# First version of a hand-synchronised gated SSM block with a top-2 mixture of experts, five engine streams over eight PSUM banks

A Trainium2 kernel in raw Bass, reviewed for correctness before it was run.

## The reference

~~~python
import numpy as np
import jax
import jax.numpy as jnp
def _softmax(x, axis=-1):
    return jax.nn.softmax(x, axis=axis)
def _gelu(x):
    return jax.nn.gelu(x, approximate=True)
def _silu(x):
    return jax.nn.silu(x)
def _sigmoid(x):
    return jax.nn.sigmoid(x)
def _layernorm(x, axis=-1, eps=1e-05):
    m = jnp.mean(x, axis=axis, keepdims=True)
    v = jnp.var(x, axis=axis, keepdims=True)
    return (x - m) / jnp.sqrt(v + eps)
def _scatter_add(tgt, idx, src, axis=0):
    return tgt.at[idx].add(src)
def _segment_sum(src, seg, n):
    return jax.ops.segment_sum(src, seg, n)
kernel_name = 'mk_flamingo_gated_d1_seqx_r8_c3305a'
def setup_inputs(seed: int=0):
    np.random.seed(seed)
    _w = jnp.asarray
    def _rec_inputs():
        import jax
        import jax.numpy as jnp
        _rk = jax.random.key(seed)
        x = 4.136e-05 + 0.9999 * jax.random.normal(jax.random.fold_in(_rk, 1), (4, 256, 256), jnp.float32)
        _lenS = 256 - jax.random.randint(jax.random.fold_in(_rk, 7), (4,), 0, max(1, 256 // 4) + 1, jnp.int32)
        _lenS2 = 256 - jax.random.randint(jax.random.fold_in(_rk, 8), (4,), 0, max(1, 256 // 4) + 1, jnp.int32)
        _ctx_1024P = jax.random.normal(jax.random.fold_in(_rk, 11), (4, 16, 128), jnp.float32)
        _ctx_1024c = jax.random.dirichlet(jax.random.fold_in(_rk, 511), 0.3 * jnp.ones((16,), jnp.float32), (4, 256))
        _ctx_1024t = jnp.einsum('bsk,bkd->bsd', _ctx_1024c, _ctx_1024P)
        _ctx_1024t = _ctx_1024t * jax.lax.rsqrt(jnp.mean(jnp.square(_ctx_1024t)) + 1e-12) * 0.953939
        ctx_1024 = -0.000292821 + 1.00034 * (_ctx_1024t + 0.3 * jax.random.normal(jax.random.fold_in(_rk, 611), (4, 256, 128), jnp.float32))
        _g = jax.random.normal(jax.random.fold_in(_rk, 9001), (2, 1), jnp.float32)
        _g = jnp.sign(_g) * jnp.maximum(jnp.abs(_g), 1.0) + (_g == 0) * 1.0
        g_xattn = _g[0]
        g_ffn = _g[1]
        return (x, ctx_1024, g_xattn, g_ffn)
    x, ctx_1024, g_xattn, g_ffn = _rec_inputs()
    def _L0_xattn_setup():
        import jax, jax.numpy as jnp
        import numpy as np
        import math
        B, L, DM = (2, 256, 128)
        DS, DC, EXP = (16, 4, 2)
        DI = EXP * DM
        DR = math.ceil(DM / 16)
        DT_MIN, DT_MAX, DT_FLOOR = (0.001, 0.1, 0.0001)
        def _ssm_forward(hidden_states, z, in_proj_w, conv_w, conv_b, x_proj_w, dt_proj_w, dt_proj_b, A_log, D):
            b = hidden_states.shape[0]
            x = jnp.einsum('ed,bld->bel', in_proj_w, hidden_states)
            xp = jnp.pad(x, ((0, 0), (0, 0), (DC - 1, 0)))
            xc = jax.lax.conv_general_dilated(xp, conv_w[:, None, :], window_strides=(1,), padding='VALID', dimension_numbers=('NCH', 'OIH', 'NCH'), feature_group_count=DI)
            u = jax.nn.silu(xc + conv_b[None, :, None])
            x_dbl = jnp.einsum('ke,bel->bkl', x_proj_w, u)
            dt_lo = x_dbl[:, :DR]
            Bm = x_dbl[:, DR:DR + DS]
            Cm = x_dbl[:, DR + DS:]
            delta = jax.nn.softplus(jnp.einsum('er,brl->bel', dt_proj_w, dt_lo) + dt_proj_b[None, :, None])
            A = -jnp.exp(A_log)
            def step(state, xs):
                d_t, B_t, C_t, u_t = xs
                dA = jnp.exp(d_t[..., None] * A)
                state = state * dA + (d_t * u_t)[..., None] * B_t[:, None, :]
                y_t = jnp.einsum('ben,bn->be', state, C_t)
                return (state, y_t)
            xs = (jnp.moveaxis(delta, -1, 0), jnp.moveaxis(Bm, -1, 0), jnp.moveaxis(Cm, -1, 0), jnp.moveaxis(u, -1, 0))
            state0 = jnp.zeros((b, DI, DS), delta.dtype)
            _, ys = jax.lax.scan(step, state0, xs)
            y = jnp.moveaxis(ys, 0, -1)
            y = y + D[None, :, None] * u
            y = y * jax.nn.silu(z)
            return jnp.swapaxes(y, 1, 2)
        key = jax.random.key(seed)
        ks = jax.random.split(key, 8)
        hidden_states = jax.random.normal(ks[0], (B, L, DM), jnp.float32)
        z = jax.random.normal(ks[1], (B, DI, L), jnp.float32)
        in_proj_w = jax.random.normal(ks[2], (DI, DM), jnp.float32) * DM ** (-0.5)
        conv_w = jax.random.normal(ks[3], (DI, DC), jnp.float32) * DC ** (-0.5)
        conv_b = jnp.zeros((DI,), jnp.float32)
        x_proj_w = jax.random.normal(ks[4], (DR + 2 * DS, DI), jnp.float32) * DI ** (-0.5)
        dt_std = DR ** (-0.5)
        dt_proj_w = jax.random.uniform(ks[5], (DI, DR), jnp.float32, -dt_std, dt_std)
        dt = jnp.exp(jax.random.uniform(ks[6], (DI,), jnp.float32) * (math.log(DT_MAX) - math.log(DT_MIN)) + math.log(DT_MIN))
        dt = jnp.clip(dt, DT_FLOOR)
        dt_proj_b = dt + jnp.log(-jnp.expm1(-dt))
        A_log = jnp.log(jnp.broadcast_to(jnp.arange(1, DS + 1, dtype=jnp.float32), (DI, DS)))
        D = jnp.ones((DI,), jnp.float32)
        return dict(hidden_states=hidden_states, z=z, in_proj_w=in_proj_w, conv_w=conv_w, conv_b=conv_b, x_proj_w=x_proj_w, dt_proj_w=dt_proj_w, dt_proj_b=dt_proj_b, A_log=A_log, D=D)
    _L0_xattn_all = _L0_xattn_setup()
    _L0_xattn_in = {k: v for k, v in _L0_xattn_all.items() if k in ('in_proj_w', 'conv_w', 'conv_b', 'x_proj_w', 'dt_proj_w', 'dt_proj_b', 'A_log', 'D')}
    del _L0_xattn_all
    def _L0_ffn_setup():
        import jax, jax.numpy as jnp
        import numpy as np
        N, S, D = (8, 256, 256)
        O = 256
        E = 8
        K = 2
        key = jax.random.key(seed)
        ks = jax.random.split(key, 5)
        scale_in = 1.0 / np.sqrt(D)
        x = jax.random.normal(ks[0], (N, S, D), dtype=jnp.float32)
        gate_w = jax.random.uniform(ks[1], (D, E), dtype=jnp.float32, minval=-scale_in, maxval=scale_in)
        gate_b = jax.random.uniform(ks[2], (E,), dtype=jnp.float32, minval=-scale_in, maxval=scale_in)
        expert_w = jax.random.uniform(ks[3], (E, D, O), dtype=jnp.float32, minval=-scale_in, maxval=scale_in)
        expert_b = jax.random.uniform(ks[4], (E, O), dtype=jnp.float32, minval=-scale_in, maxval=scale_in)
        return {'x': x, 'gate_w': gate_w, 'gate_b': gate_b, 'expert_w': expert_w, 'expert_b': expert_b}
    _L0_ffn_all = _L0_ffn_setup()
    _L0_ffn_in = {k: v for k, v in _L0_ffn_all.items() if k in ('gate_w', 'gate_b', 'expert_w', 'expert_b')}
    del _L0_ffn_all
    return {'x': x, 'ctx_1024': ctx_1024, 'g_xattn': g_xattn, 'g_ffn': g_ffn, 'L0_xattn_in_proj_w': _L0_xattn_in['in_proj_w'], 'L0_xattn_conv_w': _L0_xattn_in['conv_w'], 'L0_xattn_conv_b': _L0_xattn_in['conv_b'], 'L0_xattn_x_proj_w': _L0_xattn_in['x_proj_w'], 'L0_xattn_dt_proj_w': _L0_xattn_in['dt_proj_w'], 'L0_xattn_dt_proj_b': _L0_xattn_in['dt_proj_b'], 'L0_xattn_A_log': _L0_xattn_in['A_log'], 'L0_xattn_D': _L0_xattn_in['D'], 'L0_ffn_gate_w': _L0_ffn_in['gate_w'], 'L0_ffn_gate_b': _L0_ffn_in['gate_b'], 'L0_ffn_expert_w': _L0_ffn_in['expert_w'], 'L0_ffn_expert_b': _L0_ffn_in['expert_b']}
def reference(x, ctx_1024, g_xattn, g_ffn, L0_xattn_in_proj_w, L0_xattn_conv_w, L0_xattn_conv_b, L0_xattn_x_proj_w, L0_xattn_dt_proj_w, L0_xattn_dt_proj_b, L0_xattn_A_log, L0_xattn_D, L0_ffn_gate_w, L0_ffn_gate_b, L0_ffn_expert_w, L0_ffn_expert_b):
    import jax
    import jax.numpy as jnp
    def _L0_xattn_ref(hidden_states, z, in_proj_w, conv_w, conv_b, x_proj_w, dt_proj_w, dt_proj_b, A_log, D):
        import jax, jax.numpy as jnp
        import numpy as np
        import math
        B, L, DM = (2, 256, 128)
        DS, DC, EXP = (16, 4, 2)
        DI = EXP * DM
        DR = math.ceil(DM / 16)
        DT_MIN, DT_MAX, DT_FLOOR = (0.001, 0.1, 0.0001)
        def _ssm_forward(hidden_states, z, in_proj_w, conv_w, conv_b, x_proj_w, dt_proj_w, dt_proj_b, A_log, D):
            b = hidden_states.shape[0]
            x = jnp.einsum('ed,bld->bel', in_proj_w, hidden_states)
            xp = jnp.pad(x, ((0, 0), (0, 0), (DC - 1, 0)))
            xc = jax.lax.conv_general_dilated(xp, conv_w[:, None, :], window_strides=(1,), padding='VALID', dimension_numbers=('NCH', 'OIH', 'NCH'), feature_group_count=DI)
            u = jax.nn.silu(xc + conv_b[None, :, None])
            x_dbl = jnp.einsum('ke,bel->bkl', x_proj_w, u)
            dt_lo = x_dbl[:, :DR]
            Bm = x_dbl[:, DR:DR + DS]
            Cm = x_dbl[:, DR + DS:]
            delta = jax.nn.softplus(jnp.einsum('er,brl->bel', dt_proj_w, dt_lo) + dt_proj_b[None, :, None])
            A = -jnp.exp(A_log)
            def step(state, xs):
                d_t, B_t, C_t, u_t = xs
                dA = jnp.exp(d_t[..., None] * A)
                state = state * dA + (d_t * u_t)[..., None] * B_t[:, None, :]
                y_t = jnp.einsum('ben,bn->be', state, C_t)
                return (state, y_t)
            xs = (jnp.moveaxis(delta, -1, 0), jnp.moveaxis(Bm, -1, 0), jnp.moveaxis(Cm, -1, 0), jnp.moveaxis(u, -1, 0))
            state0 = jnp.zeros((b, DI, DS), delta.dtype)
            _, ys = jax.lax.scan(step, state0, xs)
            y = jnp.moveaxis(ys, 0, -1)
            y = y + D[None, :, None] * u
            y = y * jax.nn.silu(z)
            return jnp.swapaxes(y, 1, 2)
        return _ssm_forward(hidden_states, z, in_proj_w, conv_w, conv_b, x_proj_w, dt_proj_w, dt_proj_b, A_log, D)
    def _L0_ffn_ref(x, gate_w, gate_b, expert_w, expert_b):
        import jax, jax.numpy as jnp
        import numpy as np
        N, S, D = (8, 256, 256)
        O = 256
        E = 8
        K = 2
        gate_logits = jnp.einsum('nsd,de->nse', x, gate_w) + gate_b
        _, top_idx = jax.lax.top_k(gate_logits, K)
        all_out = jax.nn.relu(jnp.einsum('nsd,edo->nseo', x, expert_w) + expert_b)
        sel = jnp.take_along_axis(all_out, top_idx[..., None], axis=2)
        return sel.mean(axis=2)
    x = x + jnp.tanh(g_xattn[0]) * _L0_xattn_ref(ctx_1024, _layernorm(x, axis=-1), L0_xattn_in_proj_w, L0_xattn_conv_w, L0_xattn_conv_b, L0_xattn_x_proj_w, L0_xattn_dt_proj_w, L0_xattn_dt_proj_b, L0_xattn_A_log, L0_xattn_D)
    x = x + jnp.tanh(g_ffn[0]) * _L0_ffn_ref(_layernorm(x, axis=-1), L0_ffn_gate_w, L0_ffn_gate_b, L0_ffn_expert_w, L0_ffn_expert_b)
    return x
_drawn_inputs = setup_inputs
def setup_inputs(seed=0):
    import zlib
    import numpy as np
    out = dict(_drawn_inputs(seed))
    spreads = {'L0_xattn_conv_b': (0.0, 0.1), 'L0_xattn_D': (1.0, 0.2)}
    factors = {'L0_xattn_dt_proj_w': 3.029, 'L0_ffn_expert_b': 3.653}
    for name, (base, spread) in spreads.items():
        noise = np.random.default_rng([zlib.crc32(name.encode()), seed]).standard_normal(out[name].shape)
        drawn = base * np.exp(spread * noise) if base else spread * noise
        out[name] = jnp.asarray(drawn.astype(out[name].dtype))
    for name, factor in factors.items():
        out[name] = (out[name] * factor).astype(out[name].dtype)
    return out
~~~

## The kernel

A first version; none has passed the check yet.

The kernel computes the whole layer in one launch: in-projection, causal convolution, selective scan, gated residual, layer norm, and a dense evaluation of eight experts masked to the top two. The scan runs once per state index over two spans of 512 columns, with decay factors from ScalarE, scans on VectorE, products on GpSimd and the state sum accumulated by TensorE in PSUM. Span 0's gating and expert work is threaded into span 1's scan loop. Two PSUM work banks rotate through a single ordered list of items, with `work_ready` counting fills and `work_free` counting releases.

~~~python
from contextlib import ExitStack
import concourse.bass as bass
from concourse import mybir
F32 = mybir.dt.float32
BF16 = mybir.dt.bfloat16
U32 = mybir.dt.uint32
ALU = mybir.AluOpType
ACT = mybir.ActivationFunctionType
P = 128
NB = 4
L = 256
DC = 4
DI = 256
DM = 128
NS = 16
DR = 8
NE = 8
H = DI // P
SPANS = 2
BS = NB // SPANS
W = BS * L
TS = W // P
XD = DR + 2 * NS
PARTS = 3
EPS = 1e-5
RESET = 3.0e38
A_LEAST = 1e-36
COLS = {}
_at = 0
for _name, _n in (("conv_w", H * DC), ("conv_b", H), ("dt_b", H), ("a_log", H * NS), ("d", H), ("g", 2),
                  ("gate_b", NE), ("gate_w", 2 * NE), ("iota", NE), ("power", TS * 2)):
    COLS[_name] = slice(_at, _at + _n)
    _at += _n
NCOLS = _at
def flamingo_block(nc, ctxt, inpt, xpt, dtwt, vecs, ident_in, pick_in, x_in, ew_in, eb_in, out):
    es = ExitStack()
    with es:
        def sb(name, shape, dt=F32):
            return es.enter_context(nc.sbuf_tensor(name, shape, dt))
        def sem(name):
            return es.enter_context(nc.semaphore(name))
        ctx = sb("ctx", [P, SPANS, W])
        w_in = sb("w_in", [P, DI])
        w_xp = sb("w_xp", [P, H, XD])
        w_dt = sb("w_dt", [DR, DI])
        vec = sb("vec", [P, NCOLS])
        ident = sb("ident", [P, P])
        pick = sb("pick", [PARTS * 32, 32], BF16)
        xs = sb("xs", [P, NB * 2, L])
        ew = sb("ew", [P, 2, NE * DI])
        eb = sb("eb", [P, NE * DI // P])
        spread = sb("spread", [PARTS * 32, 32, P], BF16)
        a_neg = sb("a_neg", [P, H * NS])
        a_exp = sb("a_exp", [P, H * NS])
        tanh_g = sb("tanh_g", [P, 2])
        half_tanh = sb("half_tanh", [P, 1])
        gate_z = sb("gate_z", [P, NB, 2, L])
        stats = sb("stats", [P, NB * 2, 6])
        moments = sb("moments", [P, NB * 2, 2])
        rstd = sb("rstd", [P, NB * 2])
        var_eps = sb("var_eps", [P, NB * 2])
        neg_mean_rstd = sb("neg_mean_rstd", [P, NB * 2])
        ebp = sb("ebp", [P, PARTS, NE * DI // P], BF16)
        eb_rest = sb("eb_rest", [P, NE * DI // P])
        eb_rows = sb("eb_rows", [PARTS, NE * DI], BF16)
        ones = sb("ones", [PARTS, P], BF16)
        conv = sb("conv", [P, SPANS, H, W])
        u = sb("u", [P, SPANS, H, W])
        dt_lo = sb("dt_lo", [DR, SPANS, W])
        bc_parts = sb("bc_parts", [PARTS * 32, SPANS, W], BF16)
        bc_rest = sb("bc_rest", [32, W])
        bc_mid = sb("bc_mid", [32, W], BF16)
        sp_abs = sb("sp_abs", [P, H, W])
        sp_relu = sb("sp_relu", [P, H, W])
        sp_exp = sb("sp_exp", [P, H, W])
        sp_ln = sb("sp_ln", [P, H, W])
        sp_rest = sb("sp_rest", [P, H, W])
        delta = sb("delta", [P, SPANS, H, W])
        du = sb("du", [P, SPANS, H, W])
        dbu = sb("dbu", [P, 2, H, W])
        state = sb("state", [P, 2, H, W])
        c_rows = sb("c_rows", [P, 2, W])
        sc_out = sb("sc_out", [P, 3, H, W])
        yz = sb("yz", [P, H, W])
        x1 = sb("x1", [P, NB * 2, L])
        stats2 = sb("stats2", [P, NB * 2, 6])
        moments2 = sb("moments2", [P, NB * 2, 2])
        var_eps2 = sb("var_eps2", [P, NB * 2])
        rstd2 = sb("rstd2", [P, NB * 2])
        xn = sb("xn", [P, NB * 2, L])
        xnt = sb("xnt", [P, NB * 2, 2, P])
        logits = sb("logits", [P, NB * 2, NE])
        top = sb("top", [P, NB * 2, 8])
        top_at = sb("top_at", [P, NB * 2, 8], U32)
        top_f = sb("top_f", [P, NB * 2, 8])
        mask0 = sb("mask0", [P, NB * 2, NE])
        mask1 = sb("mask1", [P, NB * 2, NE])
        mask = sb("mask", [P, NB * 2, NE])
        relus = sb("relus", [P, 2, 4, 2 * DI])
        res = sb("res", [P, NB * 2, L])
        banks = [es.enter_context(nc.psum_tensor(f"bank{i}", [P, 512], F32)) for i in range(8)]
        da = banks[0:2]
        ysum = banks[2:4]
        b_bank, c_bank = banks[4], banks[5]
        work = banks[6:8]
        ld_ctx = [sem(f"ld_ctx{q}") for q in range(SPANS)]
        ld_w = sem("ld_w")
        ld_vec = sem("ld_vec")
        ld_pick = sem("ld_pick")
        ld_x = sem("ld_x")
        ld_eb = sem("ld_eb")
        ld_ew = sem("ld_ew")
        eb_moved = sem("eb_moved")
        stored = sem("stored")
        spread_made = sem("spread_made")
        ones_made = sem("ones_made")
        eb_split = sem("eb_split")
        z_vars = sem("z_vars")
        z_rstd = sem("z_rstd")
        z_bias = sem("z_bias")
        z_gated = sem("z_gated")
        tanh_done = sem("tanh_done")
        a_exped = sem("a_exped")
        a_made = sem("a_made")
        tap_done = sem("tap_done")
        conv_done = sem("conv_done")
        u_done = sem("u_done")
        dt_copied = sem("dt_copied")
        rest_made = sem("rest_made")
        parts_act = sem("parts_act")
        parts_made = sem("parts_made")
        sp_in = sem("sp_in")
        sp_exped = sem("sp_exped")
        sp_lned = sem("sp_lned")
        delta_done = sem("delta_done")
        work_ready = sem("work_ready")
        work_free = [sem(f"work_free{s}") for s in range(2)]
        b_ready, b_used = sem("b_ready"), sem("b_used")
        c_ready, c_copied = sem("c_ready"), sem("c_copied")
        da_ready = sem("da_ready")
        scanned = sem("scanned")
        scaled = sem("scaled")
        summed = sem("summed")
        y_read = sem("y_read")
        yz_done = sem("yz_done")
        x1_vars = sem("x1_vars")
        x1_rstd = sem("x1_rstd")
        xn_done = sem("xn_done")
        xnt_done = sem("xnt_done")
        masks_done = sem("masks_done")
        relu_done = sem("relu_done")
        res_done = sem("res_done")
        dve_step = sem("dve_step")
        pool_step = sem("pool_step")
        act_step = sem("act_step")
        def v(name, i=None):
            s = vec[:, COLS[name]]
            return s if i is None else s[:, i:i + 1]
        items = []
        for q in range(SPANS):
            items += [("in", q, h) for h in range(H)]
        for q in range(SPANS):
            items += [("xd", q, 0)]
            items += [("dt", q, h) for h in range(H)]
        for q in range(SPANS):
            items += [("yt", q, b) for b in range(BS)]
            items += [("xt", q, b) for b in range(BS)]
            items += [("gate", q, 0)]
            items += [("moe", q, k) for k in range(TS * 4)]
        order = {item: k for k, item in enumerate(items)}
        def bank_of(*item):
            return work[order[item] % 2]
        def open_item(pe, *item):
            k = order[item]
            if k >= 2:
                pe.wait_ge(work_free[k % 2], k // 2)
            return work[k % 2]
        def await_item(eng, *item):
            eng.wait_ge(work_ready, order[item] + 1)
            return work[order[item] % 2]
        def free_of(*item):
            return work_free[order[item] % 2]
        FIRST = 7
        def moe_units(n):
            if n < FIRST:
                return range(0)
            per = TS * 4 / (NS - FIRST)
            return range(int(round((n - FIRST) * per)), int(round((n - FIRST + 1) * per)))
        block = es.enter_context(nc.Block())
        @block.sync
        def _(sp):
            sp.dma_start(w_in[:], inpt).then_inc(ld_w, 16)
            sp.dma_start(ctx[:, 0, :], ctxt[:, 0:W]).then_inc(ld_ctx[0], 16)
            sp.dma_start(ctx[:, 1, :], ctxt[:, W:2 * W]).then_inc(ld_ctx[1], 16)
            sp.dma_start(w_xp[:], xpt.rearrange("(h p) k -> p h k", p=P)).then_inc(ld_w, 16)
            sp.dma_start(w_dt[:], dtwt).then_inc(ld_w, 16)
            sp.dma_start(ident[:], ident_in).then_inc(ld_w, 16)
            sp.dma_start(ew[:], ew_in).then_inc(ld_ew, 16)
            sp.wait_ge(eb_split, 5)
            for part in range(PARTS):
                sp.dma_start(eb_rows[part:part + 1, :], ebp[:, part, :]).then_inc(eb_moved, 16)
            for t in range(NB * 2):
                sp.wait_ge(res_done, t + 1)
                sp.dma_start(out[t // 2, (t % 2) * P:(t % 2 + 1) * P, :], res[:, t, :]).then_inc(stored, 16)
            sp.wait_ge(stored, 16 * NB * 2)
        @block.gpsimd
        def _(pool):
            nc.gpsimd.memset(ones[:], 1.0).then_inc(ones_made, 1)
            pool.wait_ge(ld_pick, 16)
            nc.gpsimd.tensor_copy(spread[:], pick[:].rearrange("p (r a) -> p r a", a=1).broadcast_to(
                [PARTS * 32, 32, P])).then_inc(spread_made, 1)
            pool.wait_ge(ld_eb, 16)
            nc.gpsimd.tensor_copy(ebp[:, 0, :], eb[:]).then_inc(eb_split, 1)
            pool.wait_ge(eb_split, 1)
            nc.gpsimd.tensor_tensor(eb_rest[:], eb[:], ebp[:, 0, :], ALU.subtract).then_inc(eb_split, 1)
            pool.wait_ge(eb_split, 2)
            nc.gpsimd.tensor_copy(ebp[:, 1, :], eb_rest[:]).then_inc(eb_split, 1)
            pool.wait_ge(eb_split, 3)
            nc.gpsimd.tensor_tensor(eb[:], eb_rest[:], ebp[:, 1, :], ALU.subtract).then_inc(eb_split, 1)
            pool.wait_ge(eb_split, 4)
            nc.gpsimd.tensor_copy(ebp[:, 2, :], eb[:]).then_inc(eb_split, 1)
            pool.wait_ge(ld_vec, 16)
            pool.wait_ge(z_vars, 1)
            nc.gpsimd.tensor_tensor(rstd[:], var_eps[:], v("power"), ALU.pow).then_inc(z_rstd, 1)
            def power(q):
                tiles = slice(q * TS, (q + 1) * TS)
                pool.wait_ge(x1_vars, q + 1)
                nc.gpsimd.tensor_tensor(rstd2[:, tiles], var_eps2[:, tiles], v("power")[:, 0:TS],
                                        ALU.pow).then_inc(x1_rstd, 1)
            for i in range(SPANS * NS):
                pool.wait_ge(scanned, 2 * i + 2)
                pool.wait_ge(c_copied, i + 1)
                if i >= 3:
                    pool.wait_ge(summed, i - 2)
                c_wide = c_rows[:, i % 2, :].rearrange("p (a w) -> p a w", a=1).broadcast_to([P, H, W])
                nc.gpsimd.tensor_tensor(sc_out[:, i % 3], state[:, i % 2], c_wide, ALU.mult).then_inc(scaled, 1)
                if i == NS + 3:
                    power(0)
            power(1)
        @block.scalar
        def _(act):
            act.dma_start(vec[:], vecs).then_inc(ld_vec, 16)
            act.dma_start(pick[:], pick_in).then_inc(ld_pick, 16)
            act.dma_start(xs[:], x_in.rearrange("b (t p) l -> p (b t) l", p=P)).then_inc(ld_x, 16)
            act.dma_start(eb[:], eb_in.rearrange("e (a c) -> (e a) c", c=NE * DI // P)).then_inc(ld_eb, 16)
            act.wait_ge(ld_vec, 16)
            nc.scalar.activation(tanh_g[:], v("g"), ACT.Tanh).then_inc(tanh_done, 1)
            for q in range(SPANS):
                for h in range(H):
                    ps = await_item(act, "in", q, h)
                    nc.scalar.activation(conv[:, q, h, :], ps[:], ACT.Identity, bias=v("conv_b", h),
                                         scale=v("conv_w", h * DC + DC - 1)).then_inc(tap_done, 1)
                for h in range(H):
                    act.wait_ge(conv_done, 2 * q + h + 1)
                    nc.scalar.activation(u[:, q, h, :], conv[:, q, h, :], ACT.Silu).then_inc(u_done, 1)
            act.wait_ge(z_bias, 1)
            for t in range(NB * 2):
                nc.scalar.activation(gate_z[:, t // 2, t % 2, :], xs[:, t, :], ACT.Silu, scale=rstd[:, t:t + 1],
                                     bias=neg_mean_rstd[:, t:t + 1]).then_inc(z_gated, 1)
            nc.scalar.activation(a_exp[:], v("a_log"), ACT.Exp).then_inc(a_exped, 1)
            def softplus(q):
                act.wait_ge(rest_made, q + 1)
                nc.scalar.activation(bc_parts[32:64, q, :], bc_rest[:], ACT.Copy).then_inc(parts_act, 1)
                for h in range(H):
                    k = 2 * q + h
                    ps = await_item(act, "dt", q, h)
                    if q:
                        act.wait_ge(delta_done, q)
                    nc.scalar.activation(sp_abs[:, h, :], ps[:], ACT.Abs, bias=v("dt_b", h)).then_inc(act_step, 1)
                    nc.scalar.activation(sp_relu[:, h, :], ps[:], ACT.Relu, bias=v("dt_b", h)).then_inc(
                        free_of("dt", q, h), 1)
                    act.wait_ge(act_step, k + 1)
                    nc.scalar.activation(sp_exp[:, h, :], sp_abs[:, h, :], ACT.Exp, scale=-1.0).then_inc(sp_exped, 1)
                for h in range(H):
                    act.wait_ge(sp_exped, 2 * q + h + 1)
                    nc.scalar.activation(sp_ln[:, h, :], sp_exp[:, h, :], ACT.Ln, bias=1.0).then_inc(sp_lned, 1)
            def relu_unit(q, k):
                tile, pair = q * TS + k // 4, k % 4
                if pair == 0 and tile >= 2:
                    act.wait_ge(res_done, tile - 1)
                ps = await_item(act, "moe", q, k)
                act.wait_ge(masks_done, q + 1)
                for j in range(2):
                    e = 2 * pair + j
                    ins = nc.scalar.activation(relus[:, tile % 2, pair, j * DI:(j + 1) * DI],
                                               ps[:, j * DI:(j + 1) * DI], ACT.Relu, scale=mask[:, tile, e:e + 1])
                    if j == 0:
                        ins.then_inc(relu_done, 1)
                    else:
                        ins.then_inc(free_of("moe", q, k), 1)
            def copy_xnt(q):
                for b in range(BS):
                    ps = await_item(act, "xt", q, b)
                    t = q * TS + 2 * b
                    nc.scalar.activation(xnt[:, t:t + 2], ps[:].rearrange("p (t k c) -> p t k c", t=2, k=2),
                                         ACT.Copy).then_inc(xnt_done, 1)
            softplus(0)
            softplus(1)
            for q in range(SPANS):
                for n in range(NS):
                    i = q * NS + n
                    if n == 0:
                        act.wait_ge(delta_done, q + 1)
                        act.wait_ge(a_made, 1)
                    for h in range(H):
                        if i >= 1:
                            act.wait_ge(scanned, 2 * (i - 1) + h + 1)
                        nc.scalar.activation(da[h][:], delta[:, q, h, :], ACT.Exp,
                                             scale=a_neg[:, h * NS + n:h * NS + n + 1]).then_inc(da_ready, 1)
                    act.wait_ge(c_ready, i + 1)
                    if i >= 2:
                        act.wait_ge(scaled, i - 1)
                    nc.scalar.activation(c_rows[:, i % 2, :], c_bank[:], ACT.Copy).then_inc(c_copied, 1)
                    if q == 1:
                        if n == 5:
                            copy_xnt(0)
                        for k in moe_units(n):
                            relu_unit(0, k)
            copy_xnt(1)
            for k in range(TS * 4):
                relu_unit(1, k)
        @block.vector
        def _(dve):
            steps = [0]
            def link(ins):
                steps[0] += 1
                ins.then_inc(dve_step, 1)
                dve.wait_ge(dve_step, steps[0])
            dve.wait_ge(ld_x, 16)
            for t in range(NB * 2):
                last = nc.vector.bn_stats(stats[:, t, :], xs[:, t, :])
            link(last)
            for t in range(NB * 2):
                last = nc.vector.bn_aggr(moments[:, t, :], stats[:, t, :])
            link(last)
            nc.vector.tensor_scalar(var_eps[:], moments[:, :, 1], EPS, None, ALU.add).then_inc(z_vars, 1)
            def convolve(q):
                for h in range(H):
                    dve.wait_ge(tap_done, 2 * q + h + 1)
                    ps = bank_of("in", q, h)[:].rearrange("p (b l) -> p b l", b=BS)
                    acc = conv[:, q, h, :].rearrange("p (b l) -> p b l", b=BS)
                    for lag in range(1, DC):
                        if lag < DC - 1:
                            link(nc.vector.scalar_tensor_tensor(
                                out=acc[:, :, lag:], in0=ps[:, :, :L - lag],
                                scalar=v("conv_w", h * DC + DC - 1 - lag), in1=acc[:, :, lag:], op0=ALU.mult,
                                op1=ALU.add))
                        else:
                            nc.vector.scalar_tensor_tensor(
                                out=acc[:, :, lag:], in0=ps[:, :, :L - lag],
                                scalar=v("conv_w", h * DC + DC - 1 - lag), in1=acc[:, :, lag:], op0=ALU.mult,
                                op1=ALU.add).then_inc(conv_done, 1)
                    dve.wait_ge(conv_done, 2 * q + h + 1)
                    dve.sem_inc(free_of("in", q, h), 1)
            convolve(0)
            convolve(1)
            dve.wait_ge(z_rstd, 1)
            nc.vector.scalar_tensor_tensor(out=neg_mean_rstd[:], in0=moments[:, :, 0], scalar=-1.0, in1=rstd[:],
                                           op0=ALU.mult, op1=ALU.mult).then_inc(z_bias, 1)
            dve.wait_ge(a_exped, 1)
            nc.vector.tensor_scalar(a_neg[:], a_exp[:], A_LEAST, -1.0, ALU.max, ALU.mult).then_inc(a_made, 1)
            def split_bc(q):
                ps = await_item(dve, "xd", q, 0)
                nc.vector.tensor_copy(dt_lo[:, q, :], ps[2 * NS:2 * NS + DR, :]).then_inc(dt_copied, 1)
                if q:
                    dve.wait_ge(parts_act, q)
                link(nc.vector.tensor_copy(bc_parts[0:32, q, :], ps[0:32, :]))
                nc.vector.tensor_tensor(bc_rest[:], ps[0:32, :], bc_parts[0:32, q, :], ALU.subtract).then_inc(
                    rest_made, 1)
                dve.wait_ge(rest_made, q + 1)
                link(nc.vector.tensor_copy(bc_mid[:], bc_rest[:]))
                nc.vector.tensor_tensor(bc_parts[64:96, q, :], bc_rest[:], bc_mid[:], ALU.subtract).then_inc(
                    parts_made, 1)
                dve.wait_ge(parts_made, q + 1)
                dve.sem_inc(free_of("xd", q, 0), 1)
            def finish_delta(q):
                for h in range(H):
                    dve.wait_ge(sp_exped, 2 * q + h + 1)
                    link(nc.vector.tensor_scalar(sp_rest[:, h, :], sp_exp[:, h, :], 1.0, -1.0, ALU.add, ALU.add))
                    link(nc.vector.tensor_tensor(sp_rest[:, h, :], sp_exp[:, h, :], sp_rest[:, h, :], ALU.subtract))
                for h in range(H):
                    dve.wait_ge(sp_lned, 2 * q + h + 1)
                    link(nc.vector.tensor_tensor(sp_rest[:, h, :], sp_ln[:, h, :], sp_rest[:, h, :], ALU.add))
                    link(nc.vector.tensor_tensor(delta[:, q, h, :], sp_relu[:, h, :], sp_rest[:, h, :], ALU.add))
                dve.wait_ge(u_done, 2 * q + 2)
                link(nc.vector.tensor_tensor(du[:, q], delta[:, q], u[:, q], ALU.mult))
                first = delta[:, q].rearrange("p h (b l) -> p h b l", b=BS)[:, :, :, 0]
                nc.vector.memset(first, RESET).then_inc(delta_done, 1)
            split_bc(0)
            split_bc(1)
            finish_delta(0)
            finish_delta(1)
            dve.wait_ge(tanh_done, 1)
            link(nc.vector.tensor_scalar(half_tanh[:], tanh_g[:, 1:2], 0.5, None, ALU.mult))
            def make_dbu(i):
                q = i // NS
                dve.wait_ge(b_ready, i + 1)
                if i >= 2:
                    dve.wait_ge(scanned, 2 * (i - 1))
                b_wide = b_bank[:].rearrange("p (a w) -> p a w", a=1).broadcast_to([P, H, W])
                nc.vector.tensor_tensor(dbu[:, i % 2], b_wide, du[:, q], ALU.mult).then_inc(b_used, 1)
            def scan(i):
                for h in range(H):
                    dve.wait_ge(b_used, i + 1)
                    dve.wait_ge(da_ready, 2 * i + h + 1)
                    if i >= 2:
                        dve.wait_ge(scaled, i - 1)
                    nc.vector.tensor_tensor_scan(state[:, i % 2, h, :], da[h][:], dbu[:, i % 2, h, :], 0.0,
                                                 ALU.mult, ALU.add).then_inc(scanned, 1)
            def gate_y(q):
                dve.wait_ge(summed, (q + 1) * NS)
                for h in range(H):
                    link(nc.vector.scalar_tensor_tensor(out=conv[:, q, h, :], in0=u[:, q, h, :], scalar=v("d", h),
                                                        in1=ysum[h][:], op0=ALU.mult, op1=ALU.add))
                dve.sem_inc(y_read, 1)
                dve.wait_ge(z_gated, NB * 2)
                for h in range(H):
                    nc.vector.tensor_tensor(yz[:, h, :].rearrange("p (b l) -> p b l", b=BS),
                                            conv[:, q, h, :].rearrange("p (b l) -> p b l", b=BS),
                                            gate_z[:, q * BS:(q + 1) * BS, h, :], ALU.mult).then_inc(yz_done, 1)
            def residual(q):
                for b in range(BS):
                    ps = await_item(dve, "yt", q, b)
                    t = q * TS + 2 * b
                    nc.vector.scalar_tensor_tensor(out=x1[:, t:t + 2, :], in0=ps[:].rearrange("p (t c) -> p t c", t=2),
                                                   scalar=tanh_g[:, 0:1], in1=xs[:, t:t + 2, :], op0=ALU.mult,
                                                   op1=ALU.add).then_inc(free_of("yt", q, b), 1)
                for b in range(BS):
                    k = order[("yt", q, b)]
                    dve.wait_ge(work_free[k % 2], k // 2 + 1)
                for t in range(q * TS, (q + 1) * TS):
                    last = nc.vector.bn_stats(stats2[:, t, :], x1[:, t, :])
                link(last)
                for t in range(q * TS, (q + 1) * TS):
                    last = nc.vector.bn_aggr(moments2[:, t, :], stats2[:, t, :])
                link(last)
                tiles = slice(q * TS, (q + 1) * TS)
                nc.vector.tensor_scalar(var_eps2[:, tiles], moments2[:, tiles, 1], EPS, None, ALU.add).then_inc(
                    x1_vars, 1)
            def normalize(q):
                dve.wait_ge(x1_rstd, q + 1)
                for t in range(q * TS, (q + 1) * TS):
                    nc.vector.tensor_scalar(xn[:, t, :], x1[:, t, :], moments2[:, t, 0:1], rstd2[:, t:t + 1],
                                            ALU.subtract, ALU.mult).then_inc(xn_done, 1)
            def choose(q):
                tiles = slice(q * TS, (q + 1) * TS)
                ps = await_item(dve, "gate", q, 0)
                gate_b = v("gate_b").rearrange("p (a e) -> p a e", a=1).broadcast_to([P, TS, NE])
                link(nc.vector.tensor_tensor(logits[:, tiles, :], ps[:, 0:TS * NE].rearrange("p (t e) -> p t e", t=TS),
                                             gate_b, ALU.add))
                dve.sem_inc(free_of("gate", q, 0), 1)
                for t in range(q * TS, (q + 1) * TS):
                    last = nc.vector.max(top[:, t, :], logits[:, t, :])
                link(last)
                for t in range(q * TS, (q + 1) * TS):
                    last = nc.vector.max_index(top_at[:, t, :], top[:, t, :], logits[:, t, :])
                link(last)
                link(nc.vector.tensor_copy(top_f[:, tiles, 0:2], top_at[:, tiles, 0:2]))
                iota = v("iota").rearrange("p (a e) -> p a e", a=1).broadcast_to([P, TS, NE])
                for m, place in ((mask0, 0), (mask1, 1)):
                    last = nc.vector.tensor_tensor(m[:, tiles, :], iota,
                                                   top_f[:, tiles, place:place + 1].broadcast_to([P, TS, NE]),
                                                   ALU.is_equal)
                link(last)
                nc.vector.tensor_tensor(mask[:, tiles, :], mask0[:, tiles, :], mask1[:, tiles, :],
                                        ALU.add).then_inc(masks_done, 1)
            def finish_tile(t):
                s = t % 2
                k = order[("moe", t // TS, (t % TS) * 4 + 3)]
                dve.wait_ge(work_free[k % 2], k // 2 + 1)
                dve.wait_ge(work_free[(k - 1) % 2], (k - 1) // 2 + 1)
                dve.wait_ge(relu_done, 4 * t + 4)
                for a, b in ((0, 1), (2, 3)):
                    last = nc.vector.tensor_tensor(relus[:, s, a], relus[:, s, a], relus[:, s, b], ALU.add)
                link(last)
                link(nc.vector.tensor_tensor(relus[:, s, 0], relus[:, s, 0], relus[:, s, 2], ALU.add))
                nc.vector.tensor_tensor(relus[:, s, 1, 0:DI], relus[:, s, 0, 0:DI], relus[:, s, 0, DI:], ALU.add).then_inc(
                    dve_step, 1)
                steps[0] += 1
                dve.wait_ge(dve_step, steps[0])
                nc.vector.scalar_tensor_tensor(out=res[:, t, :], in0=relus[:, s, 1, 0:DI], scalar=half_tanh[:, 0:1],
                                               in1=x1[:, t, :], op0=ALU.mult, op1=ALU.add).then_inc(res_done, 1)
            make_dbu(0)
            for i in range(SPANS * NS):
                if i + 1 < SPANS * NS:
                    make_dbu(i + 1)
                scan(i)
                n = i - NS
                if n == 1:
                    gate_y(0)
                if n == 2:
                    residual(0)
                if n == 4:
                    normalize(0)
                if n == 6:
                    choose(0)
                if n >= 0:
                    for t in range(TS):
                        if 4 * t + 3 in moe_units(n - 1):
                            finish_tile(t)
            for t in range(TS):
                if 4 * t + 3 in moe_units(NS - 1):
                    finish_tile(t)
            gate_y(1)
            residual(1)
            normalize(1)
            choose(1)
            for t in range(TS, 2 * TS):
                finish_tile(t)
        @block.tensor
        def _(pe):
            pe.wait_ge(ld_w, 64)
            for q in range(SPANS):
                pe.wait_ge(ld_ctx[q], 16)
                for h in range(H):
                    ps = open_item(pe, "in", q, h)
                    nc.tensor.matmul(ps[:], w_in[:, h * P:(h + 1) * P], ctx[:, q, :], start=True,
                                     stop=True).then_inc(work_ready, 1)
            for q in range(SPANS):
                pe.wait_ge(u_done, 2 * q + 2)
                ps = open_item(pe, "xd", q, 0)
                for h in range(H):
                    ins = nc.tensor.matmul(ps[0:XD, :], w_xp[:, h, :], u[:, q, h, :], start=(h == 0),
                                           stop=(h == H - 1))
                ins.then_inc(work_ready, 1)
                pe.wait_ge(dt_copied, q + 1)
                for h in range(H):
                    ps = open_item(pe, "dt", q, h)
                    nc.tensor.matmul(ps[:], w_dt[:, h * P:(h + 1) * P], dt_lo[:, q, :], start=True,
                                     stop=True).then_inc(work_ready, 1)
            def spread_bc(i):
                q, n = i // NS, i % NS
                if i == 0:
                    pe.wait_ge(spread_made, 1)
                if n == 0:
                    pe.wait_ge(parts_made, q + 1)
                    pe.wait_ge(parts_act, q + 1)
                if i >= 1:
                    pe.wait_ge(b_used, i)
                nc.tensor.matmul(b_bank[:], spread[:, n, :], bc_parts[:, q, :], start=True, stop=True).then_inc(
                    b_ready, 1)
                if i >= 1:
                    pe.wait_ge(c_copied, i)
                nc.tensor.matmul(c_bank[:], spread[:, NS + n, :], bc_parts[:, q, :], start=True, stop=True).then_inc(
                    c_ready, 1)
            def sum_states(i):
                q, n = i // NS, i % NS
                pe.wait_ge(scaled, i + 1)
                if n == 0 and q:
                    pe.wait_ge(y_read, q)
                for h in range(H):
                    ins = nc.tensor.matmul(ysum[h][:], ident[:], sc_out[:, i % 3, h, :], start=(n == 0),
                                           stop=(n == NS - 1))
                ins.then_inc(summed, 1)
            def turn_y(q):
                pe.wait_ge(yz_done, 2 * q + 2)
                for b in range(BS):
                    ps = open_item(pe, "yt", q, b)
                    for t in range(2):
                        for h in range(H):
                            at = b * L + t * P
                            ins = nc.tensor.transpose(ps[:, (t * 2 + h) * P:(t * 2 + h + 1) * P],
                                                      yz[:, h, at:at + P], ident[:])
                    ins.then_inc(work_ready, 1)
            def turn_xn(q):
                for b in range(BS):
                    pe.wait_ge(xn_done, q * TS + 2 * b + 2)
                    ps = open_item(pe, "xt", q, b)
                    for t in range(2):
                        for k in range(2):
                            ins = nc.tensor.transpose(ps[:, (t * 2 + k) * P:(t * 2 + k + 1) * P],
                                                      xn[:, q * TS + 2 * b + t, k * P:(k + 1) * P], ident[:])
                    ins.then_inc(work_ready, 1)
            def gates(q):
                pe.wait_ge(xnt_done, BS * (q + 1))
                ps = open_item(pe, "gate", q, 0)
                gate_w = v("gate_w").rearrange("p (k e) -> p k e", k=2)
                for t in range(TS):
                    for k in range(2):
                        ins = nc.tensor.matmul(ps[:, t * NE:(t + 1) * NE], xnt[:, q * TS + t, k, :], gate_w[:, k, :],
                                               start=(k == 0), stop=(k == 1))
                ins.then_inc(work_ready, 1)
            def expert_pair(q, k):
                t, pair = q * TS + k // 4, k % 4
                cols = slice(pair * 2 * DI, (pair + 1) * 2 * DI)
                if k == 0 and q == 0:
                    pe.wait_ge(ld_ew, 16)
                    pe.wait_ge(eb_moved, 16 * PARTS)
                    pe.wait_ge(ones_made, 1)
                ps = open_item(pe, "moe", q, k)
                nc.tensor.matmul(ps[:], ones[:], eb_rows[:, cols], start=True, stop=False)
                for c in range(2):
                    ins = nc.tensor.matmul(ps[:], xnt[:, t, c, :], ew[:, c, cols], start=False, stop=(c == 1))
                ins.then_inc(work_ready, 1)
            spread_bc(0)
            for i in range(SPANS * NS):
                if i + 1 < SPANS * NS:
                    spread_bc(i + 1)
                if i >= 1:
                    sum_states(i - 1)
                n = i - NS
                if n == 2:
                    turn_y(0)
                if n == 5:
                    turn_xn(0)
                if n == 6:
                    gates(0)
                if n >= 0:
                    for k in moe_units(n):
                        expert_pair(0, k)
            sum_states(SPANS * NS - 1)
            turn_y(1)
            turn_xn(1)
            gates(1)
            for k in range(TS * 4):
                expert_pair(1, k)
def kernel(x, ctx_1024, g_xattn, g_ffn, L0_xattn_in_proj_w, L0_xattn_conv_w, L0_xattn_conv_b, L0_xattn_x_proj_w,
           L0_xattn_dt_proj_w, L0_xattn_dt_proj_b, L0_xattn_A_log, L0_xattn_D, L0_ffn_gate_w, L0_ffn_gate_b,
           L0_ffn_expert_w, L0_ffn_expert_b):
    import numpy as np
    import ml_dtypes
    import concourse.bacc as bacc
    from concourse.bass_utils import run_bass_kernel_spmd
    def halves(a):
        a = np.asarray(a).reshape(H, P, -1)
        return a.transpose(1, 0, 2).reshape(P, -1)
    def rows(a):
        return np.broadcast_to(np.asarray(a).reshape(1, -1), (P, np.asarray(a).size))
    vecs = np.concatenate([
        halves(L0_xattn_conv_w), halves(L0_xattn_conv_b), halves(L0_xattn_dt_proj_b), halves(L0_xattn_A_log),
        halves(L0_xattn_D), rows(g_xattn), rows(g_ffn), rows(L0_ffn_gate_b), halves(L0_ffn_gate_w),
        rows(np.arange(NE, dtype=np.float32)), rows(np.full(TS * 2, -0.5, np.float32))], axis=1)
    pick = np.tile(np.eye(32, dtype=ml_dtypes.bfloat16), (PARTS, 1))
    xp = np.asarray(L0_xattn_x_proj_w)
    arrays = {
        "ctxt": np.asarray(ctx_1024).transpose(2, 0, 1).reshape(DM, NB * L),
        "inpt": np.asarray(L0_xattn_in_proj_w).T,
        "xpt": np.concatenate([xp[DR:], xp[:DR]], axis=0).T,
        "dtwt": np.asarray(L0_xattn_dt_proj_w).T,
        "vecs": vecs,
        "ident_in": np.eye(P, dtype=np.float32),
        "pick_in": pick,
        "x_in": np.asarray(x),
        "ew_in": np.asarray(L0_ffn_expert_w).reshape(NE, 2, P, DI).transpose(2, 1, 0, 3).reshape(P, 2, NE * DI),
        "eb_in": np.asarray(L0_ffn_expert_b),
    }
    arrays = {k: np.ascontiguousarray(a) for k, a in arrays.items()}
    nc = bacc.Bacc("TRN2", target_bir_lowering=False, num_devices=1)
    aps = {k: nc.dram_tensor(k, a.shape, mybir.dt.from_np(a.dtype), kind="ExternalInput").ap()
           for k, a in arrays.items()}
    out = nc.dram_tensor("out", (NB, L, DI), F32, kind="ExternalOutput").ap()
    flamingo_block(nc, **aps, out=out)
    return run_bass_kernel_spmd(nc, [arrays], core_ids=[0]).results[0]["out"]
~~~

## The check

The check is the build for the chip, then a run in the instruction-level simulator with its race detector on. The run must end, and the outputs must be finite and agree with the reference within bounds. The ways it can end:

A. it passes
B. a data race: two accesses to the same memory (SBUF, PSUM or DRAM) that nothing orders, a PSUM bank conflict among them
C. a semaphore race: a wait that different increments can meet, or an increment or clear that is not ordered with a wait and can change what the wait sees
D. deadlock or hang: instructions wait on each other for ever, whether the build finds the cycle, the simulator stops, or the run times out
E. NaN or inf turns up in an output or on the way
F. wrong values: finite, but they differ from the reference by more than the check allows
G. a read of memory that was never written or still holds another tile's data, or an access out of bounds
H. the build refuses the kernel: no space, an operand or instruction that the hardware rules do not allow, or a check of the builder such as low-precision accumulation
I. the chip stops the program with an error

## The review, before the run

**Work-bank ring (least trust).** `items` numbers every use of banks 6 and 7. `in` is 0–3, `xd`/`dt` are 4–9, `yt` of span 0 is 10–11, `xt` is 12–13, `gate` is 14, and `moe` is 15–30. TensorE opens them in that order, and `pe.wait_ge(work_free[k % 2], k // 2)` needs every earlier item of that slot to have been released once.

Releases, kind by kind:
- `in`: `dve.sem_inc(free_of("in", q, h), 1)`, one each.
- `xd`: `dve.sem_inc(free_of("xd", q, 0), 1)`.
- `dt`: the Relu's `then_inc(free_of("dt", q, h), 1)`.
- `yt`: the `scalar_tensor_tensor` in `residual`.
- `gate`: `choose`. `moe`: the second Relu of `relu_unit`.
- `xt`: the only reader is `copy_xnt`, whose activation ends `ACT.Copy).then_inc(xnt_done, 1)`. No line anywhere names `free_of("xt", ...)`.

Slot 0 before item 14 holds items 0, 2, 4, 6, 8, 10 and 12. Six are released and item 12 is not. In `gates(0)` the wait on `xnt_done` passes at 2. Then `open_item(pe, "gate", 0, 0)` waits for `work_free[0] >= 7` while the count stands at 6. The next release on that slot comes from item 14 itself, in `choose(0)`, which waits for `work_ready >= 15`. TensorE and VectorE therefore wait on each other, and the other engines run dry behind them. Slot 1 has the same gap at item 13, which item 15 would meet. `xnt_done` does order the data, but it does not advance the counter that the ring waits on.

**Is that point reached?** Items 4–9 open with release counts 2, 2, 3, 3, 4, 4, all supplied. `softplus(1)` waits for `delta_done >= 1`, and `finish_delta(0)` gives it without needing span 1's `dt` items. In the scan, `make_dbu(i + 1)` needs `b_ready = i + 2`. TensorE issues that B matmul after `b_used = i + 1`, before it waits on `c_copied`. `gate_y(0)` supplies `y_read` before `sum_states(16)` needs it. `yt` opens at 5 and 5, `xt` at 6 and 6, all met. `power(0)` runs after Pool trip 19, before `normalize(0)` in trip 20. Execution reaches `gates(0)` in trip 22.

**Races up to there.**
- `da[h]` is rewritten only after `scanned` covers the previous trip.
- `dbu`, `state` and `c_rows` have two slots, each guarded two trips back. `sc_out` has three, guarded by `summed >= i - 2`.
- `bc_rest` is rewritten after `parts_act >= 1`. The `sp_*` buffers are rewritten after `delta_done`.
- VectorE dependent pairs are linked through `dve_step` or through a wait on the semaphore that the first instruction increments, since program order alone does not make such a read safe, as the Trainium skill's page "VectorE: DVE Perf Modes" says.
- Each `work_free` slot is incremented by different engines, but TensorE's open of the next item orders those increments.

**Space and operands.** SBUF use is about 204,140 bytes per partition against roughly 208 KiB usable on the "SBUF — State Buffer" page. PSUM is exactly eight banks. Partition starts of the compute operands are 0, 32 and 64. GpSimd touches no PSUM. The DMA from `ebp[:, part, :]` (128×16) to a 1×2048 row relies on equal element counts only, a small build risk.

**Numerics.** The convolution taps match the lags. The B/C/dt order in `xpt` matches the row slices. Three bf16 parts restore B and C closely. `RESET` drives the decay to zero at each batch start: `exp` of a hugely negative or -inf argument is 0. The `log1p` correction is sound. `gate_z` uses x's rows as channels, as the reference does. All 96 rows of `bc_parts` are written before the spread matmul.

Chances: A 1%, B 2%, C 1%, D 90%, E 1%, F 1%, G 1%, H 3%, I 0%.

Forecast: D

## The result

The version produced NaN or inf.

~~~text
NonfiniteError: dt.float32@delta_set:[[2048, 128], [1, 512]]_scaled_and_biased has 256 nonfinite elements, 0.390625%
~~~

## The repair

A later version passed the same check. Against the failing version:

~~~diff
--- before.py
+++ after.py
@@ -23,8 +23,8 @@
 XD = DR + 2 * NS
 PARTS = 3
 EPS = 1e-5
-RESET = 3.0e38
-A_LEAST = 1e-36
+RESET = 1.0e30
+A_LEAST = 1e-27
 COLS = {}
 _at = 0
 for _name, _n in (("conv_w", H * DC), ("conv_b", H), ("dt_b", H), ("a_log", H * NS), ("d", H), ("g", 2),
@@ -146,7 +146,6 @@
         x1_vars = sem("x1_vars")
         x1_rstd = sem("x1_rstd")
         xn_done = sem("xn_done")
-        xnt_done = sem("xnt_done")
         masks_done = sem("masks_done")
         relu_done = sem("relu_done")
         res_done = sem("res_done")
@@ -178,6 +177,9 @@
         def await_item(eng, *item):
             eng.wait_ge(work_ready, order[item] + 1)
             return work[order[item] % 2]
+        def await_read(eng, *item):
+            k = order[item]
+            eng.wait_ge(work_free[k % 2], k // 2 + 1)
         def free_of(*item):
             return work_free[order[item] % 2]
         FIRST = 7
@@ -293,7 +295,7 @@
                     ps = await_item(act, "xt", q, b)
                     t = q * TS + 2 * b
                     nc.scalar.activation(xnt[:, t:t + 2], ps[:].rearrange("p (t k c) -> p t k c", t=2, k=2),
-                                         ACT.Copy).then_inc(xnt_done, 1)
+                                         ACT.Copy).then_inc(free_of("xt", q, b), 1)
             softplus(0)
             softplus(1)
             for q in range(SPANS):
@@ -426,8 +428,7 @@
                                                    scalar=tanh_g[:, 0:1], in1=xs[:, t:t + 2, :], op0=ALU.mult,
                                                    op1=ALU.add).then_inc(free_of("yt", q, b), 1)
                 for b in range(BS):
-                    k = order[("yt", q, b)]
-                    dve.wait_ge(work_free[k % 2], k // 2 + 1)
+                    await_read(dve, "yt", q, b)
                 for t in range(q * TS, (q + 1) * TS):
                     last = nc.vector.bn_stats(stats2[:, t, :], x1[:, t, :])
                 link(last)
@@ -466,9 +467,8 @@
                                         ALU.add).then_inc(masks_done, 1)
             def finish_tile(t):
                 s = t % 2
-                k = order[("moe", t // TS, (t % TS) * 4 + 3)]
-                dve.wait_ge(work_free[k % 2], k // 2 + 1)
-                dve.wait_ge(work_free[(k - 1) % 2], (k - 1) // 2 + 1)
+                for pair in (2, 3):
+                    await_read(dve, "moe", t // TS, (t % TS) * 4 + pair)
                 dve.wait_ge(relu_done, 4 * t + 4)
                 for a, b in ((0, 1), (2, 3)):
                     last = nc.vector.tensor_tensor(relus[:, s, a], relus[:, s, a], relus[:, s, b], ALU.add)
@@ -572,7 +572,8 @@
                                                       xn[:, q * TS + 2 * b + t, k * P:(k + 1) * P], ident[:])
                     ins.then_inc(work_ready, 1)
             def gates(q):
-                pe.wait_ge(xnt_done, BS * (q + 1))
+                for b in range(BS):
+                    await_read(pe, "xt", q, b)
                 ps = open_item(pe, "gate", q, 0)
                 gate_w = v("gate_w").rearrange("p (k e) -> p k e", k=2)
                 for t in range(TS):
~~~

## Which parts matter

Each of these was run through the same check:

- only the part of the repair at lines 26 to 27 (from `RESET = 3.0e38`) of the failing version: deadlocked ("DeadlockException: Deadlock detected! / simulate(): machine quiescent with 41 timeline(s) still parked — deadlock: /   core 0 I-1075: parked on SemWait { wait: SyncWait { sync_type: semaphore, id: 131, ant_name: Some("work_ready"), wait_mode: sem_ge_imm, wait_value: Some(15), wait_reg: None }, receive_overhead_ns: 7 }")
- only the part of the repair at lines 181 to 181 (from `def free_of(*item):`) of the failing version: produced NaN or inf, as before
- only the part of the repair at lines 296 to 296 (from `ACT.Copy).then_inc(xnt_done, 1)`) of the failing version: produced NaN or inf, as before
- the repair without its part at lines 26 to 27 (from `RESET = 3.0e38`) of the failing version: produced NaN or inf, as before
- the repair without its part at lines 149 to 149 (from `xnt_done = sem("xnt_done")`) of the failing version: passed the check
- the repair without its part at lines 429 to 430 (from `k = order[("yt", q, b)]`) of the failing version: passed the check

## Why

**The fault.** Two lines meet in one instruction. `RESET = 3.0e38` is written by `nc.vector.memset(first, RESET)` into the first column of each batch in `delta`. The scan loop on ScalarE then reads `delta[:, q, h, :]` with `ACT.Exp` and `scale=a_neg[:, h * NS + n:h * NS + n + 1]`. The activation multiplies by the scale before it takes the exponential, and in the reset columns that product does not fit in fp32 from n = 1 on.

**The arithmetic.** The reference sets `A_log` to the log of 1 to 16, the same for every channel, and the second `setup_inputs` leaves it alone. So `a_neg` is about -(n + 1) on every partition.
- Trip i = 0 (n = 0): 3.0e38 × -1 = -3.0e38. This is finite, since fp32 ends near 3.4e38.
- Trip i = 1 (n = 1): 3.0e38 × -2 = -6.0e38. This overflows to -inf.

**The message.** The pattern `[[2048, 128], [1, 512]]` matches one `[:, q, h, :]` slice of `delta`: its row is 2 × 2 × 512 = 2048 elements. The slice has 128 × 512 = 65536 elements. A span holds two batches, so it has two reset columns: 2 × 128 = 256 elements, which is 0.390625%. The suffix `_scaled_and_biased` names the product, not the stored tensor and not the exponential. The message prints no trip; i = 1, h = 0 follows from the arithmetic as the first overflow.

The -inf would not have changed a value, because `exp` of it is the 0 that the reset wants. The check stops at a nonfinite intermediate all the same.

**What removes it.** Lines 26 to 27 do. With 1.0e30, the largest product is about 1.6e31 in size, which is finite and still decays to 0. The repair without these lines gave the same NaN or inf result. With only these lines the kernel got past the point and failed differently. For this message they are both needed and sufficient, and the overflow itself is gone.

The two constants were run only together. By the arithmetic, `RESET` alone clears the message, because `a_exp` is at least about 1 and the clamp never acts on these inputs. `A_LEAST` moves to keep the reset strong for a tiny A: 1e30 × 1e-27 = 1000, where 3e38 × 1e-36 gave 300. `RESET` alone was not run.

**The second fault behind it.** With only lines 26 to 27 the kernel deadlocked on `work_ready` at 15. Item 14 is `("gate", 0, 0)`, so the waiter is VectorE in `choose(0)`, in trip i = 22 (n = 6). The fifteenth increment is due from TensorE's `gates(0)`, also in its trip 22. Before its matmuls, `open_item` needs `work_free[0]` at 7. Items 0, 2, 4, 6, 8 and 10 give six; item 12, an `xt`, is never released. Slot 0's next release would come from `choose(0)` itself. The printed text shows the `work_ready` wait; TensorE's wait is read from the code.

Line 296, which makes `copy_xnt` increment `free_of("xt", q, b)`, supplies that release. `gates` must then stop waiting on `xnt_done`, which nothing increments any more, and it uses `await_read` from the hunk at line 181. Lines 26 to 27 with just these three hunks were not run.

**Unrelated lines.** Removing the `xnt_done` declaration (line 149) and rewriting the waits in `residual` (lines 429 to 430) are tidying: the repair passed without each. The `finish_tile` hunk writes the same two waits through the helper; no run isolates it.

## On a chip

The overflow alone should do no harm on a chip: the Trainium skill's page "ScalarE: Activation LUTs" gives `exp` of -Inf as a measured 0, which is the decay the reset wants, so here it is the checker that objects. The missing `xt` release behind it would hang a chip too, which rests on the code and on the deadlock shown in the run with only lines 26 to 27 repaired.

## The review in hindsight

The step that went wrong is in the numerics: "`RESET` drives the decay to zero at each batch start: `exp` of a hugely negative or -inf argument is 0." It saw that the argument could be -inf and asked only what `exp` returns. It did not ask whether the check tolerates an infinity on the way, though case E says it does not, and it gave E 1%.

One multiplication would have settled it: 3.0e38 against a scale of -2 at n = 1, with `A_log` printed in the reference as the log of 1 to 16.

The deadlock it forecast is real. The run with only lines 26 to 27 repaired stopped on `work_ready` at 15, the `choose(0)` wait that it had worked out, and line 296 adds the release it found missing.

What failed was the order. "Execution reaches `gates(0)` in trip 22" was argued from semaphores alone, while the overflow comes in trip 1. The question was how the kernel fails first, and the section on whether the point is reached never tested the values computed on the way.

## What to carry to other kernels

When a sentinel near the fp32 limit is fed to an instruction that scales its input, multiply it by the largest scale: a product that overflows fails a check of intermediates even if the final function maps infinity to the right value. Choose a sentinel that stays finite at the largest scale and still does its work at the smallest, and move any clamp that is paired with it. In a ring of banks counted by semaphores, list the release of every kind of item, since a semaphore that only orders the data does not advance the ring. After finding one fault, look for an earlier one on the path to it.
